# Reordering the per-batch prologue of the state-space layer: B/C convolution, segment-sum bank assignment, and the C·B Gram product with its masked copy

A Trainium2 kernel in raw Bass, reviewed for correctness before it was run.

## The reference

~~~python
import numpy as np
import jax
import jax.numpy as jnp
def _softmax(x, axis=-1):
    return jax.nn.softmax(x, axis=axis)
def _gelu(x):
    return jax.nn.gelu(x, approximate=True)
def _silu(x):
    return jax.nn.silu(x)
def _sigmoid(x):
    return jax.nn.sigmoid(x)
def _layernorm(x, axis=-1, eps=1e-05):
    m = jnp.mean(x, axis=axis, keepdims=True)
    v = jnp.var(x, axis=axis, keepdims=True)
    return (x - m) / jnp.sqrt(v + eps)
def _scatter_add(tgt, idx, src, axis=0):
    return tgt.at[idx].add(src)
def _segment_sum(src, seg, n):
    return jax.ops.segment_sum(src, seg, n)
kernel_name = 'mk_adaln_d1_jaxref_r8_3d2d8e'
def setup_inputs(seed: int=0):
    np.random.seed(seed)
    _w = jnp.asarray
    def _L0_attn_setup():
        import jax, jax.numpy as jnp
        import numpy as np
        B_, S_, E_ = (1, 256, 256)
        NH, P_, N_, G_, K_, CS = (64, 64, 128, 1, 4, 32)
        INTER = NH * P_
        CONV_DIM = INTER + 2 * G_ * N_
        PROJ = INTER + CONV_DIM + NH
        EPS = 1e-05
        def segsum(x):
            L = x.shape[-1]
            i = jnp.arange(L)
            strict = i[:, None] > i[None, :]
            X = jnp.where(strict, x[..., :, None], 0.0)
            S = jnp.cumsum(X, axis=-2)
            return jnp.where(i[:, None] >= i[None, :], S, -jnp.inf)
        key = jax.random.key(seed)
        ks = jax.random.split(key, 6)
        return {'input_states': jax.random.normal(ks[0], (B_, S_, E_), dtype=jnp.float32), 'mask': jnp.ones((B_, 1, S_), dtype=jnp.int32), 'W_in': jax.random.normal(ks[1], (PROJ, E_), dtype=jnp.float32) * 0.02, 'conv_w': jax.random.normal(ks[2], (CONV_DIM, K_), dtype=jnp.float32) * 0.2, 'conv_b': jnp.zeros((CONV_DIM,), dtype=jnp.float32), 'dt_bias': jnp.ones((NH,), dtype=jnp.float32), 'A_log': jnp.log(jnp.arange(1, NH + 1, dtype=jnp.float32)), 'D': jnp.ones((NH,), dtype=jnp.float32), 'norm_w': jnp.ones((INTER,), dtype=jnp.float32), 'W_out': jax.random.normal(ks[3], (E_, INTER), dtype=jnp.float32) * 0.02}
    _L0_attn_in = _L0_attn_setup()
    def _L0_ffn_setup():
        import jax, jax.numpy as jnp
        import numpy as np
        B, S, H = (2, 64, 256)
        E, I, K = (64, 176, 6)
        NS = 2
        SH_I = I * NS
        key = jax.random.key(seed)
        ks = jax.random.split(key, 6)
        s = 0.02
        return {'hidden_states': jax.random.normal(ks[0], (B, S, H), jnp.float32), 'gate_w': jax.random.normal(ks[1], (E, H), jnp.float32) * s, 'experts_w1': jax.random.normal(ks[2], (E, I, H), jnp.float32) * s, 'experts_w2': jax.random.normal(ks[3], (E, H, I), jnp.float32) * s, 'shared_gate_up': jax.random.normal(ks[4], (2 * SH_I, H), jnp.float32) * s, 'shared_down': jax.random.normal(ks[5], (H, SH_I), jnp.float32) * s}
    _L0_ffn_in = _L0_ffn_setup()
    _L0_c = _w((lambda *s: np.random.randn(*s).astype(np.float32) * 0.05)(4, 256))
    _L0_wmod = _w((lambda *s: np.random.randn(*s).astype(np.float32) * 0.05)(256, 6 * 256) * 256 ** (-0.5))
    _d = {'L0_attn_input_states': _L0_attn_in['input_states'], 'L0_attn_mask': _L0_attn_in['mask'], 'L0_attn_W_in': _L0_attn_in['W_in'], 'L0_attn_conv_w': _L0_attn_in['conv_w'], 'L0_attn_conv_b': _L0_attn_in['conv_b'], 'L0_attn_dt_bias': _L0_attn_in['dt_bias'], 'L0_attn_A_log': _L0_attn_in['A_log'], 'L0_attn_D': _L0_attn_in['D'], 'L0_attn_norm_w': _L0_attn_in['norm_w'], 'L0_attn_W_out': _L0_attn_in['W_out'], 'L0_ffn_gate_w': _L0_ffn_in['gate_w'], 'L0_ffn_experts_w1': _L0_ffn_in['experts_w1'], 'L0_ffn_experts_w2': _L0_ffn_in['experts_w2'], 'L0_ffn_shared_gate_up': _L0_ffn_in['shared_gate_up'], 'L0_ffn_shared_down': _L0_ffn_in['shared_down'], 'L0_c': _L0_c, 'L0_wmod': _L0_wmod}
    _x0 = _d['L0_attn_input_states']
    _d['L0_attn_input_states'] = jax.random.normal(jax.random.fold_in(jax.random.key(seed), 1), (4, 512, 256), dtype=_x0.dtype)
    del _x0
    return _d
def reference(L0_attn_input_states, L0_attn_mask, L0_attn_W_in, L0_attn_conv_w, L0_attn_conv_b, L0_attn_dt_bias, L0_attn_A_log, L0_attn_D, L0_attn_norm_w, L0_attn_W_out, L0_ffn_gate_w, L0_ffn_experts_w1, L0_ffn_experts_w2, L0_ffn_shared_gate_up, L0_ffn_shared_down, L0_c, L0_wmod):
    def _L0_attn_ref(input_states, mask, W_in, conv_w, conv_b, dt_bias, A_log, D, norm_w, W_out):
        import jax, jax.numpy as jnp
        import numpy as np
        B_, S_, E_ = (1, 256, 256)
        NH, P_, N_, G_, K_, CS = (64, 64, 128, 1, 4, 32)
        INTER = NH * P_
        CONV_DIM = INTER + 2 * G_ * N_
        PROJ = INTER + CONV_DIM + NH
        EPS = 1e-05
        def segsum(x):
            L = x.shape[-1]
            i = jnp.arange(L)
            strict = i[:, None] > i[None, :]
            X = jnp.where(strict, x[..., :, None], 0.0)
            S = jnp.cumsum(X, axis=-2)
            return jnp.where(i[:, None] >= i[None, :], S, -jnp.inf)
        B, S, E = input_states.shape
        proj = input_states @ W_in.T
        gate = proj[..., :INTER]
        h_BC = proj[..., INTER:INTER + CONV_DIM]
        dt = proj[..., INTER + CONV_DIM:]
        xpad = jnp.pad(h_BC, ((0, 0), (K_ - 1, 0), (0, 0)))
        conv = conv_b
        for i in range(K_):
            conv = conv + xpad[:, i:i + S, :] * conv_w[:, i]
        h_BC = jax.nn.silu(conv)
        hidden = h_BC[..., :INTER]
        Bm = h_BC[..., INTER:INTER + G_ * N_]
        Cm = h_BC[..., INTER + G_ * N_:]
        A = -jnp.exp(A_log)
        dt = jnp.clip(jax.nn.softplus(dt + dt_bias), 0.0)
        Hs = hidden.reshape(B, S, NH, P_).astype(jnp.float32)
        Bm = jnp.tile(Bm.reshape(B, S, G_, N_).astype(jnp.float32), (1, 1, NH // G_, 1))
        Cm = jnp.tile(Cm.reshape(B, S, G_, N_).astype(jnp.float32), (1, 1, NH // G_, 1))
        D_resid = D[None, None, :, None] * Hs
        Hdt = Hs * dt[..., None]
        At = A * dt
        C_ = S // CS
        Hc = Hdt.reshape(B, C_, CS, NH, P_)
        Ac = At.reshape(B, C_, CS, NH)
        Bc = Bm.reshape(B, C_, CS, NH, N_)
        Cc = Cm.reshape(B, C_, CS, NH, N_)
        Ap = jnp.transpose(Ac, (0, 3, 1, 2))
        A_cum = jnp.cumsum(Ap, axis=-1)
        L_tri = jnp.exp(segsum(Ap))
        Gm = jnp.einsum('bclhn,bcshn->bclsh', Cc, Bc)
        M = Gm * jnp.transpose(L_tri, (0, 2, 3, 4, 1))
        Yd = jnp.einsum('bclsh,bcshp->bclhp', M, Hc)
        decay = jnp.exp(A_cum[..., -1:] - A_cum)
        Bd = Bc * jnp.transpose(decay, (0, 2, 3, 1))[..., None]
        states = jnp.einsum('bclhn,bclhp->bchpn', Bd, Hc)
        Sd = jnp.transpose(jnp.exp(A_cum), (0, 2, 3, 1))
        Yoff = jnp.einsum('bclhn,bchpn->bclhp', Cc, states) * Sd[..., None]
        y = (Yd + Yoff).reshape(B, S, NH, P_) + D_resid
        y = y.reshape(B, S, INTER)
        yf = y.astype(jnp.float32) * jax.nn.silu(gate.astype(jnp.float32))
        var = jnp.mean(yf * yf, axis=-1, keepdims=True)
        yn = norm_w * (yf * jax.lax.rsqrt(var + EPS))
        return yn @ W_out.T
    def _L0_ffn_ref(hidden_states, gate_w, experts_w1, experts_w2, shared_gate_up, shared_down):
        import jax, jax.numpy as jnp
        import numpy as np
        B, S, H = (2, 64, 256)
        E, I, K = (64, 176, 6)
        NS = 2
        SH_I = I * NS
        orig_shape = hidden_states.shape
        x = hidden_states.reshape(-1, orig_shape[-1])
        router_logits = x @ gate_w.T
        probs = jax.nn.softmax(router_logits, axis=-1)
        topk_w, topk_idx = jax.lax.top_k(probs, K)
        topk_w = topk_w / jnp.sum(topk_w, axis=-1, keepdims=True)
        combine = jnp.sum(jax.nn.one_hot(topk_idx, E, dtype=x.dtype) * topk_w[..., None], axis=1)
        h = jax.nn.silu(jnp.einsum('th,eih->tei', x, experts_w1))
        y = jnp.einsum('tei,ehi->teh', h, experts_w2)
        routed_out = jnp.einsum('teh,te->th', y, combine)
        gu = x @ shared_gate_up.T
        g, u = jnp.split(gu, 2, axis=-1)
        shared_out = jax.nn.silu(g) * u @ shared_down.T
        return (routed_out + shared_out).reshape(orig_shape)
    x = L0_attn_input_states
    mod = (_silu(L0_c) @ L0_wmod).reshape(L0_c.shape[0], 6, 1, -1)
    sa, ca, ga, sb, cb, gb = (mod[:, 0], mod[:, 1], mod[:, 2], mod[:, 3], mod[:, 4], mod[:, 5])
    ga = (2 * (ga >= 0) - 1) * jnp.maximum(jnp.abs(ga), 0.25)
    gb = (2 * (gb >= 0) - 1) * jnp.maximum(jnp.abs(gb), 0.25)
    h = _layernorm(x, axis=-1) * (1 + ca) + sa
    x = x + ga * _L0_attn_ref(h, L0_attn_mask, L0_attn_W_in, L0_attn_conv_w, L0_attn_conv_b, L0_attn_dt_bias, L0_attn_A_log, L0_attn_D, L0_attn_norm_w, L0_attn_W_out)
    h = _layernorm(x, axis=-1) * (1 + cb) + sb
    x = x + gb * _L0_ffn_ref(h, L0_ffn_gate_w, L0_ffn_experts_w1, L0_ffn_experts_w2, L0_ffn_shared_gate_up, L0_ffn_shared_down)
    return x
_drawn_inputs = setup_inputs
def setup_inputs(seed=0):
    import zlib
    import numpy as np
    out = dict(_drawn_inputs(seed))
    spreads = {'L0_attn_conv_b': (0.0, 0.1),
     'L0_attn_dt_bias': (1.0, 0.6),
     'L0_attn_D': (1.0, 0.2),
     'L0_attn_norm_w': (1.0, 0.2)}
    factors = {'L0_attn_A_log': 8.0,
     'L0_ffn_gate_w': 8.0,
     'L0_ffn_experts_w1': 8.0,
     'L0_ffn_experts_w2': 8.0,
     'L0_ffn_shared_gate_up': 8.0,
     'L0_ffn_shared_down': 8.0}
    for name, (base, spread) in spreads.items():
        noise = np.random.default_rng([zlib.crc32(name.encode()), seed]).standard_normal(out[name].shape)
        drawn = base * np.exp(spread * noise) if base else spread * noise
        out[name] = jnp.asarray(drawn.astype(out[name].dtype))
    for name, factor in factors.items():
        out[name] = (out[name] * factor).astype(out[name].dtype)
    return out
~~~

## The kernel before

This version passed the check below.

Parts that the change does not touch are left out, as marked.

~~~python
from contextlib import ExitStack
import numpy as np
import concourse.bass as bass
from concourse import mybir
P = 128
F32 = mybir.dt.float32
F32R = mybir.dt.float32r
U32 = mybir.dt.uint32
ALU = mybir.AluOpType
ACT = mybir.ActivationFunctionType
AX_X = mybir.AxisListType.X
BATCH, SEQ, EMB = 4, 512, 256
HEADS, HEAD_DIM, STATE, TAPS, CHUNK = 64, 64, 128, 4, 32
INTER = HEADS * HEAD_DIM
EXPERTS, EXP_INNER, TOP_K = 64, 176, 6
SHARED_INNER = 2 * EXP_INNER
EPS = 1e-5
TOKENS = BATCH * SEQ
KE = EMB // P
TILES = SEQ // P
PAIRS = INTER // P
CPT = P // CHUNK
SEG = HEADS * CHUNK
SEG_UNIT = 2 * SEQ
UNITS_PER_TILE = SEG // SEG_UNIT
HPU = SEG_UNIT // CHUNK
IN_COLS = 2 * KE * P
NW_AT, D_AT, TAP_AT = 0, 1, 2
SCALARS = TAP_AT + TAPS + 1
W1_COLS = KE * EXP_INNER
IHALF = EXP_INNER // 2
ECOLS = W1_COLS + 2 * EMB
HALVES = 2
BPH = BATCH // HALVES
SH_CHUNKS = -(-SHARED_INNER // P)
UNITS = SH_CHUNKS * BPH
GTILES = TOKENS // P
ETILES = (TOKENS * TOP_K) // P + EXPERTS
EROWS = ETILES * P
DEEP = 4
ZERO_COLS = EROWS * EMB // (BATCH * PAIRS // 2 * P)
TINY = -1.0
# ... lines 43 to 49 left out
def routing_constants():
    k = np.arange(P)
    return np.concatenate([k[:, None] < k[None, :], (k[:, None] <= k[None, :])[:, :EXPERTS],
                           np.tile(np.arange(ETILES), (P, 1)), np.tile(np.arange(GTILES) * P, (P, 1))], 1).astype(np.float32)
def program(nc, x_t, in_w, out_w, scalars, bc_w, bc_conv, dt_w, dt_bias, a_log, c_t, mod_w, gate_w, shared_w,
            shared_d, expert_w, const, route_const, grouped, outputs, out_t):
    ctx = ExitStack()
    with ctx:
        def sem(name):
            return ctx.enter_context(nc.semaphore(name))
        START = {"wi_lo": 2, "wo_lo": 2, "gate": 2, "y_done": 2, "out_mm": 2, "y_sq": 2, "y_hi": 2, "attn_res": 1,
# ... lines 61 to 65 left out
        def sb(name, shape, dt=F32, on=ctx):
            return on.enter_context(nc.sbuf_tensor(name, shape, dt))
        CONSTS = 4 * P + 2 * CHUNK
# ... lines 69 to 97 left out
        RC = P + EXPERTS + ETILES + GTILES
# ... lines 99 to 204 left out
        bank = [ctx.enter_context(nc.psum_tensor(f"bank{i}", [P, SEQ], F32)) for i in range(8)]
# ... lines 206 to 212 left out
        S = {}
# ... lines 214 to 235 left out
        SETUP = 7 * 16
# ... lines 237 to 300 left out
        def _(pe):
# ... lines 302 to 306 left out
            def norm(phase):
# ... lines 308 to 316 left out
                for b in range(BATCH):
# ... lines 318 to 331 left out
                    for t in range(TILES):
                        i = mm(p_rstd[r % 2][:, t * P:(t + 1) * P], ones, rdiag[:, r % 2, t, :], start=True, stop=True)
                    i.then_inc(S["rstd_mm"], 1)
            def slot(b, j, par, do_in=True, do_mid=True, do_out="mid"):
                g = b * PAIRS + j
                x = bass.ds(b * SEQ, SEQ)
                if do_in:
                    pe.wait_ge(S["wi_lo"], START["wi_lo"] + g + 1)
                    pe.wait_ge(S["taps"], START["taps"] + (TAPS - 1) * g)
                    for k in range(KE):
                        w = slice((KE + k) * P, (KE + k + 1) * P)
                        i = split_mm(p_hid[:, :], wi_hi[:, par, w], wi_lo[:, par, w], h_hi[:, k, x], h_lo[:, k, x],
                                     k == 0, k == KE - 1)
                    i.then_inc(S["hid"], 1)
                if do_mid:
                    q = 1 - par
                    pe.wait_ge(S["silu_x"], g)
# ... lines 349 to 352 left out
                if do_in:
                    pe.wait_ge(S["silu_g"], START["silu_g"] + g)
                    for k in range(KE):
                        w = slice(k * P, (k + 1) * P)
                        i = split_mm(p_gate[:, :], wi_hi[:, par, w], wi_lo[:, par, w], h_hi[:, k, x], h_lo[:, k, x],
                                     k == 0, k == KE - 1)
                    i.then_inc(S["gate"], 1)
                if do_mid:
                    pe.wait_ge(S["xt_done"], START["xt_done"] + g)
                    pe.wait_ge(S["m_done"], g)
                    pe.wait_ge(S["y_skip"], START["y_skip"] + g - 1)
                    for t in range(TILES):
                        for hd in range(2):
                            i = mm(p_y[:, t * P:(t + 1) * P], xt[:, t, hd * HEAD_DIM:hd * HEAD_DIM + P], m[:, t, hd, :],
                                   start=hd == 0, stop=hd == 1)
                    i.then_inc(S["ssm"], 1)
                if do_out:
                    pe.wait_ge(S["y_lo"], g - 1)
                    pe.wait_ge(S["wo_lo"], START["wo_lo"] + g - 1)
                    for k in range(KE):
                        w = slice(k * P, (k + 1) * P)
                        i = split_mm(p_out[k][:, :], wo_hi[:, par, w], wo_lo[:, par, w], y_hi[:, par, :], y_lo[:, par, :],
                                     do_out == "first", do_out == "last")
                    i.then_inc(S["out_mm"], 1)
            pe.wait_ge(S["mod_in"], 3 * 16)
            pe.wait_ge(S["silu_c"], 1)
            for n in range(6 * KE):
                for k in range(KE):
                    i = mm(p_out[0][:, n * BATCH:(n + 1) * BATCH], modw[:, k, n * P:(n + 1) * P], cact[:, k, :],
                           start=k == 0, stop=k == KE - 1)
            i.then_inc(S["mod_mm"], 1)
            pe.wait_ge(S["x_in"], 16 * BATCH)
            norm(0)
            pe.wait_ge(S["setup_lo"], 3)
            pe.wait_ge(S["normed_lo"], BATCH * KE)
            with pe.Fori(0, BATCH) as b:
                x0 = b * SEQ
                pe.wait_ge(S["attn_res"], START["attn_res"] + b * KE)
                x = bass.ds(b * SEQ, SEQ)
                for p, hi, lo, done in ((p_turn, dtw_hi, dtw_lo, "dt_mm"), (p_hid, bcw_hi[:, 0], bcw_lo[:, 0], "bc_mm"),
                                        (p_gate, bcw_hi[:, 1], bcw_lo[:, 1], "bc_mm")):
                    for k in range(KE):
                        i = split_mm(p[:, :], hi[:, k, :], lo[:, k, :], h_hi[:, k, x], h_lo[:, k, x],
                                     k == 0, k == KE - 1)
                    i.then_inc(S[done], 1)
                pe.wait_ge(S["dt_plus"], b + 1)
                for t in range(TILES):
                    i = nc.tensor.transpose(p_y[:, t * P:(t + 1) * P], dt_head[:, t * P:(t + 1) * P], ident)
                i.then_inc(S["dt_turned"], 1)
                pe.wait_ge(S["bc_silu"], 2 * b + 2)
                for t in range(TILES):
                    i = mm(p_out[0][:, t * P:(t + 1) * P], bcf[:, 0, t * P:(t + 1) * P], bcf[:, 1, t * P:(t + 1) * P],
                           start=True, stop=True)
                i.then_inc(S["g_mm"], 1)
                with pe.Fori(0, TILES) as t:
                    for n in range(UNITS_PER_TILE):
                        r = (b * TILES + t) * UNITS_PER_TILE + n
                        pe.wait_ge(S["mov_lo"], r + 1)
                        for c in range(2):
                            pe.wait_ge(S["seg_exp"], START["seg_exp"] + 4 * r + 2 * c - 6)
                            col = slice(c * SEQ, (c + 1) * SEQ)
                            hi, lo = mov_hi[:, n, col], mov_lo[:, n, col]
                            heads = bass.ds(t * HEADS + n * HPU + c * (HPU // 2), HPU // 2)
                            mm(bank[4 * n + c][:, :], later_r, hi, start=True, stop=False)
                            mm(bank[4 * n + c][:, :], later_r, lo, start=False, stop=False)
                            mm(bank[4 * n + c][:, :], ident_r, mask_r[:, None, :].broadcast_to([P, HPU // 2, CHUNK]),
                               start=False, stop=True).then_inc(S["seg_mm"], 1)
                            mm(bank[4 * n + 2 + c][:, :], same_r, hi, start=True, stop=False)
                            mm(bank[4 * n + 2 + c][:, :], same_r, lo, start=False, stop=False)
                            for part_ in (at_hi, at_lo):
                                a = part_[:, :, :].rearrange("p t h -> p (t h)")[:, heads]
                                i = mm(bank[4 * n + 2 + c][:, :], later_r, a[:, :, None].broadcast_to([P, HPU // 2, CHUNK]),
                                       start=False, stop=part_ is at_lo)
                            i.then_inc(S["seg_mm"], 1)
                pe.wait_ge(S["seg_exp"], START["seg_exp"] + 4 * (b + 1) * TILES * UNITS_PER_TILE)
                pe.wait_ge(S["g_done"], 2 * (b + 1))
                slot(b, 0, 0, do_mid=False, do_out="")
                slot(b, 1, 1, do_out="")
                slot(b, 2, 0, do_out="first")
                slot(b, 3, 1)
                with pe.Fori(2, PAIRS // 2) as jj:
                    slot(b, 2 * jj, 0)
                    slot(b, 2 * jj + 1, 1)
                slot(b, PAIRS, 0, do_in=False)
                slot(b, PAIRS + 1, 1, do_in=False, do_mid=False, do_out="last")
                pe.wait_ge(S["ssq_done"], START["ssq_done"] + (b + 1) * PAIRS)
                for t in range(TILES):
                    i = mm(p_hid[:, 8 * t:8 * t + 8], ssq[:, t * P:(t + 1) * P], ones[:, 0:8], start=True, stop=True)
                i.then_inc(S["ssq_mm"], 1)
                pe.wait_ge(S["ssq_wide"], b + 1)
                for t in range(TILES):
                    i = mm(p_gate[:, t * P:(t + 1) * P], ones, rinv_diag[:, t * P:(t + 1) * P], start=True, stop=True)
                i.then_inc(S["rinv_mm"], 1)
            pe.wait_ge(S["attn_res"], START["attn_res"] + BATCH * KE)
            norm(1)
            for b in range(BATCH):
                pe.wait_ge(S["normed_lo"], (BATCH + b + 1) * KE)
                for t in range(TILES):
                    g = b * TILES + t
                    x = slice(g * P, (g + 1) * P)
                    for k in range(KE):
                        i = split_mm(p_logit[g // 8][:, (g % 8) * EXPERTS:(g % 8 + 1) * EXPERTS], h_hi[:, k, x], h_lo[:, k, x],
                                     gatew_hi[:, k, :], gatew_lo[:, k, :], k == 0, k == KE - 1)
            i.then_inc(S["logit"], 1)
            for b in range(BATCH):
                if b >= 1:
                    pe.wait_ge(S["h_copied"], b)
                for t in range(TILES):
                    x = slice(b * SEQ + t * P, b * SEQ + (t + 1) * P)
                    for k in range(KE):
                        o = p_turned[t // 2][:, (t % 2) * EMB + k * P:(t % 2) * EMB + (k + 1) * P]
                        mm(o, h_hi[:, k, x], ident_r, start=True, stop=False)
                        i = mm(o, h_lo[:, k, x], ident_r, start=False, stop=True)
                i.then_inc(S["h_turned"], 1)
            pe.wait_ge(S["taken"], 1)
            pe.wait_ge(S["sum8"], 2)
            for g in (7, 15):
                i = mm(p_count[0:EXPERTS, 0:8], sum8[:, g, :], ones[:, 0:8], start=g == 7, stop=g == 15)
            i.then_inc(S["count_mm"], 1)
            pe.wait_ge(S["earlier"], 3)
            for n in range(2):
                o = p_rank[n][:, :].rearrange("p (t e) -> p t e", t=8)
                mm(o, before_r[:, :], taken_r[:, 8 * n:8 * n + 8, :], start=True, stop=False)
                i = mm(o, ones[:, :], earlier[:, 8 * n:8 * n + 8, :], start=False, stop=True)
            i.then_inc(S["rank_mm"], 1)
            pe.wait_ge(S["tiles_done"], 1)
            mm(p_offset[:, 0:EXPERTS], tiles_row[0:EXPERTS, :], before[0:EXPERTS, 0:EXPERTS], start=True, stop=True)
            mm(p_offset[0:EXPERTS, EXPERTS:EXPERTS + 8], upto_e[0:EXPERTS, :], tiles_row[0:EXPERTS, 0:8],
               start=True, stop=True).then_inc(S["offset_mm"], 1)
            pe.wait_ge(S["passed"], 1)
            mm(p_owner[:, 0:ETILES], ones[0:EXPERTS, :], passed[0:EXPERTS, :], start=True, stop=True)\
                .then_inc(S["owner_mm"], 1)
            pe.wait_ge(S["setup_lo"], 5)
            pe.wait_ge(S["h_copied"], BATCH)
            pe.wait_ge(S["owners"], 1)
            def down(u, w_hi, w_lo, rows, q, first=False, last=False):
                hi, lo = hw_hi[0:rows, q, :], hw_lo[0:rows, q, :]
                pe.wait_ge(S["hw_hi"], START["hw_hi"] + u + 1)
                for k in range(KE):
                    w = slice(k * P, (k + 1) * P)
                    mm(p_moe[q * KE + k][:, :], w_hi[0:rows, w], hi, start=first, stop=False)
                    mm(p_moe[q * KE + k][:, :], w_lo[0:rows, w], hi, start=False, stop=False)
                pe.wait_ge(S["weighted"], START["weighted"] + u + 1)
                for k in range(KE):
                    i = mm(p_moe[q * KE + k][:, :], w_hi[0:rows, k * P:(k + 1) * P], lo, start=False, stop=last)
                i.then_inc(S["expert_mm"], 1)
            with pe.Fori(0, HALVES) as hf:
# ... lines 500 to 517 left out
                SU = SH_CHUNKS * BPH
# ... lines 519 to 542 left out
            def second(n, r):
# ... lines 544 to 552 left out
                i.then_inc(S["second_mm"], 1)
            def step(n, r, before_it=True, ahead=True):
                if ahead:
                    turn(n + (r + 2) // DEEP, (r + 2) % DEEP)
# ... lines 557 to 580 left out
        def _(act):
# ... lines 582 to 584 left out
            act.wait_ge(S["mod_in"], 3 * 16)
            f(cact[:, :, :], cvec[:, :, :], ACT.Silu).then_inc(S["silu_c"], 1)
            f(consts_r[:, :], consts[:, 0:3 * P + 2 * CHUNK], ACT.Identity).then_inc(S["consts_cast"], 1)
            act.wait_ge(S["setup"], SETUP)
            for dst, src in ((dtw_hi, dtw), (bcw_hi, bcw), (gatew_hi, gatew)):
                high(dst[:], src[:]).then_inc(S["setup_hi"], 1)
            f(aexp[:, :], alog[:, :], ACT.Exp).then_inc(S["aneg_exp"], 1)
            def norm(phase):
                def square(b):
# ... lines 594 to 615 left out
            def take_in(b, j, par):
# ... lines 617 to 619 left out
                high(wi_hi[:, par, :], wi[:, par, :]).then_inc(S["wi_hi"], 1)
            def slot(b, j, par, do_in=True, next_in=True, take_out=True, finish=True):
                g = b * PAIRS + j
                if finish:
# ... lines 624 to 627 left out
                if do_in:
                    def col(at_):
                        return scal[:, bass.ds(j, 1), at_:at_ + 1].rearrange("p a n -> p (a n)")
                    act.wait_ge(S["hid"], g + 1)
                    f(acc[:, par, :], p_hid[:, :], ACT.Identity, bias=col(TAP_AT + TAPS),
                      scale=col(TAP_AT + TAPS - 1)).then_inc(S["tap0"], 1)
                if finish:
                    act.wait_ge(S["ssq_done"], START["ssq_done"] + g - 2)
                    f(ysq[:, :], y[:, par, :], ACT.Square).then_inc(S["y_sq"], 1)
                if next_in:
                    take_in(b, j + 1, 1 - par)
                if do_in:
                    act.wait_ge(S["gate"], START["gate"] + g + 1)
                    f(gs[:, par, :], p_gate[:, :], ACT.Silu).then_inc(S["silu_g"], 1)
                    act.wait_ge(S["taps"], START["taps"] + (TAPS - 1) * (g + 1))
                    f(xf[:, par, :], acc[:, par, :], ACT.Silu).then_inc(S["silu_x"], 1)
                if take_out:
                    q = 1 - par
                    act.wait_ge(S[f"wo{q}"], 8 * (g - 1 - q) + 16)
                    act.wait_ge(S["out_mm"], START["out_mm"] + g - 2)
                    high(wo_hi[:, q, :], wo[:, q, :]).then_inc(S["wo_hi"], 1)
            act.wait_ge(S["mod_chain"], 10)
            norm(0)
            with act.Fori(0, BATCH) as b:
                act.wait_ge(S["z_done"], 2 * b + 2)
                f(zexp[:, :], zabs[:, :], ACT.Exp, scale=-1.0).then_inc(S["dt_exp"], 1)
                act.wait_ge(S["dt_exp"], b + 1)
                f(zln[:, :], zexp[:, :], ACT.Ln, bias=1.0).then_inc(S["dt_ln"], 1)
                for n, p in enumerate((p_hid, p_gate)):
                    act.wait_ge(S["bc_mm"], 2 * b + n + 1)
                    f(bcacc[:, n, :], p[:, :], ACT.Identity, bias=bcc[:, n, TAPS:TAPS + 1],
                      scale=bcc[:, n, TAPS - 1:TAPS]).then_inc(S["bc_tap0"], 1)
                act.wait_ge(S["at_done"], b + 1)
                high(at_hi[:, :, :], at[:, :, :]).then_inc(S["at_split_hi"], 1)
                act.wait_ge(S["bc_taps"], 2 * (TAPS - 1) * (b + 1))
                for n in range(2):
                    f(bcf[:, n, :], bcacc[:, n, :], ACT.Silu).then_inc(S["bc_silu"], 1)
                with act.Fori(0, TILES) as t:
                    for n in range(UNITS_PER_TILE):
                        r = (b * TILES + t) * UNITS_PER_TILE + n
                        act.wait_ge(S["seg_done"], START["seg_done"] + r - 1)
                        for c in range(2):
                            act.wait_ge(S["seg_mm"], START["seg_mm"] + 4 * r + 2 * c + 2)
                            f(e1[:, n, c * SEQ:(c + 1) * SEQ], bank[4 * n + c][:, :], ACT.Exp).then_inc(S["seg_exp"], 1)
                            f(e2[:, n, c * SEQ:(c + 1) * SEQ], bank[4 * n + 2 + c][:, :], ACT.Exp).then_inc(S["seg_exp"], 1)
                take_in(b, 0, 0)
                act.wait_ge(S["seg_done"], START["seg_done"] + (b + 1) * TILES * UNITS_PER_TILE)
                slot(b, 0, 0, take_out=False, finish=False)
                slot(b, 1, 1, finish=False)
                with act.Fori(1, PAIRS // 2 - 1) as jj:
                    slot(b, 2 * jj, 0)
                    slot(b, 2 * jj + 1, 1)
                slot(b, PAIRS - 2, 0)
                slot(b, PAIRS - 1, 1, next_in=False)
                slot(b, PAIRS, 0, do_in=False, next_in=False)
                slot(b, PAIRS + 1, 1, do_in=False, next_in=False, take_out=False)
                act.wait_ge(S["ssq_var"], b + 1)
                f(rms, ms, ACT.Sqrt).then_inc(S["ssq_std"], 1)
            act.wait_ge(S["attn_res"], START["attn_res"] + BATCH * KE)
            norm(1)
            act.wait_ge(S["ffn_in"], 3 * 16)
            act.wait_ge(S["setup_raw"], 3)
            f(before_r[:, :], before, ACT.Identity).then_inc(S["setup_hi"], 1)
            for dst, src in ((shw_hi, shw), (shd_hi, shd)):
                high(dst[:], src[:]).then_inc(S["setup_hi"], 1)
            act.wait_ge(S["lsub_done"], 2)
            f(lexp[:, :, :], lsub[:, :, :], ACT.Exp).then_inc(S["lexp_done"], 1)
            for b in range(BATCH):
                act.wait_ge(S["h_turned"], b + 1)
                for n in range(2):
                    i = f(ht[:, b * TILES + 2 * n:b * TILES + 2 * n + 2, :], p_turned[n][:, :].rearrange("p (t n) -> p t n", t=2),
                          ACT.Identity)
                i.then_inc(S["h_copied"], 1)
            def unit(u, q, rows=P):
                act.wait_ge(S["inner"], u + 1)
                act.wait_ge(S["weighted"], START["weighted"] + u - 1)
                f(hs[0:rows, q, :], p_inner[q][0:rows, :], ACT.Silu).then_inc(S["inner_silu"], 1)
                act.wait_ge(S["prod"], u + 1)
                act.wait_ge(S["expert_mm"], START["expert_mm"] + u - 1)
# ... lines 707 to 715 left out
            def rows_in(n, r):
# ... lines 717 to 719 left out
                high(xe_hi[:, r, :], p_x[r % 2][:, 0:EMB]).then_inc(S["x_hi"], 1)
            def step(n, r, ahead1=True, ahead=True):
                i_ = DEEP * n + r
                if ahead1:
# ... lines 724 to 727 left out
                act.wait_ge(S["first_mm"], START["first_mm"] + i_ + 1)
                f(hid[0:IHALF, r % 2, :], p_first[r % 2][0:IHALF, 0:2 * P], ACT.Silu).then_inc(S["hid_silu"], 1)
                act.wait_ge(S["second_mm"], START["second_mm"] + i_ - 1)
                act.wait_ge(S["hid_silu"], START["hid_silu"] + i_ + 1)
# ... lines 732 to 741 left out
        def _(dve):
            v = nc.vector
            def low(dst, src, hi):
                return v.tensor_tensor(dst, src, hi.bitcast(F32), ALU.subtract)
            for n, (name, credit) in enumerate(START.items()):
                v.memset(start[:, n:n + 1], 0.0).then_inc(S[name], credit)
            v.memset(zeros_out[:, :], 0.0).then_inc(S["zeros_set"], 1)
            dve.wait_ge(S["setup"], SETUP)
            dve.wait_ge(S["setup_hi"], 3)
            for dst, src, hi in ((dtw_lo, dtw, dtw_hi), (bcw_lo, bcw, bcw_hi), (gatew_lo, gatew, gatew_hi)):
                low(dst[:], src[:], hi[:]).then_inc(S["setup_lo"], 1)
            dve.wait_ge(S["mod_mm"], 1)
            v.tensor_copy(mod[:, :, :], p_out[0][:, 0:6 * KE * BATCH].rearrange("p (n b) -> p n b", b=BATCH))\
# ... lines 755 to 778 left out
            def norm(phase):
# ... lines 780 to 790 left out
                for b in range(BATCH):
# ... lines 792 to 804 left out
                    v.tensor_tensor(rdiag[:, r % 2], ident[:, None, :].broadcast_to([P, TILES, P]),
                                    rstd[:, r % 2, :, None].broadcast_to([P, TILES, P]), ALU.mult).then_inc(S["rstd_wide"], 1)
                    if b + 1 < BATCH:
                        centre(b + 1)
                    dve.wait_ge(S["rstd_mm"], r + 1)
                    dve.wait_ge(S["squared"], r + 1)
                    v.tensor_tensor(xc[:, r % 2], xc[:, r % 2], p_rstd[r % 2][:, None, :].broadcast_to([P, KE, SEQ]),
                                    ALU.mult).then_inc(S["xhat"], 1)
                split(BATCH - 1, phase)
# ... lines 814 to 819 left out
            def tap(d, dst, src, taps, done, base):
                if d > 1:
                    dve.wait_ge(S[done], START.get(done, 0) + base + d - 1)
                v.scalar_tensor_tensor(dst[:, d:], src[:, 0:SEQ - d], taps(TAPS - 1 - d), dst[:, d:],
                                       ALU.mult, ALU.add).then_inc(S[done], 1)
            def conv(dst, src, taps, done, base):
                for d in range(1, TAPS):
                    tap(d, dst, src, taps, done, base)
            def moving(b, t, n):
                r = (b * TILES + t) * UNITS_PER_TILE + n
                dve.wait_ge(S["seg_mm"], START["seg_mm"] + 4 * (r - 1))
                a = at[:, :, :].rearrange("p t h -> p (t h)")[:, bass.ds(t * HEADS + n * HPU, HPU)]
                v.tensor_tensor(mov_hi[:, n, :].rearrange("p (h l) -> p h l", l=CHUNK),
                                a[:, :, None].broadcast_to([P, HPU, CHUNK]),
                                upto[:, None, :].broadcast_to([P, HPU, CHUNK]), ALU.mult).then_inc(S["mov_hi"], 1)
            def segments(b, t, n):
                r = (b * TILES + t) * UNITS_PER_TILE + n
                dve.wait_ge(S["seg_exp"], START["seg_exp"] + 4 * (r + 1))
                J = PAIRS // UNITS_PER_TILE
                out = el[:, n * J:(n + 1) * J, bass.ds(t, 1), :, :].rearrange("p j a h l -> p j (a h l)")
                v.tensor_tensor(out, e1[:, n, :].rearrange("p (j n) -> p j n", j=J),
                                e2[:, n, :].rearrange("p (j n) -> p j n", j=J), ALU.add).then_inc(S["seg_done"], 1)
            def slot(b, j, par, do_in=True, do_mid=True, finish=True):
                g = b * PAIRS + j
                q = 1 - par
                def col(pair, at_):
                    return scal[:, bass.ds(pair, 1), at_:at_ + 1].rearrange("p a n -> p (a n)")
                if do_mid:
                    dve.wait_ge(S["ssm"], START["ssm"] + g - 1)
                    e = el[:, bass.ds(j - 1, 1), :, :, :].rearrange("p a t h l -> p (a t h) l")
                    v.tensor_tensor(m[:, :, :, :].rearrange("p t h (r l) -> p (t h) r l", l=CHUNK),
                                    e[:, :, None, :].broadcast_to([P, TILES * 2, CPT, CHUNK]),
                                    gmask[:, :, :, :].rearrange("p t h (r l) -> p (t h) r l", l=CHUNK), ALU.mult)\
                        .then_inc(S["m_done"], 1)
                    dve.wait_ge(S["turned"], g)
                    d = dt[:, :, bass.ds(2 * (j - 1), 2)]
                    v.tensor_tensor(xt[:, :, :].rearrange("p t (a n) -> p t a n", a=3)[:, :, 0:3:2, :],
                                    p_turn[:, :].rearrange("p (t a n) -> p t a n", t=TILES, a=2),
                                    d[:, :, :, None].broadcast_to([P, TILES, 2, HEAD_DIM]), ALU.mult)\
                        .then_inc(S["xt_done"], 1)
                if do_in:
                    dve.wait_ge(S["tap0"], g + 1)
                    tap(1, acc[:, par, :], p_hid, lambda n: col(j, TAP_AT + n), "taps", (TAPS - 1) * g)
                if finish:
                    dve.wait_ge(S["y_hi"], START["y_hi"] + g - 1)
                    dve.wait_ge(S["out_mm"], START["out_mm"] + g - 3)
                    v.scalar_tensor_tensor(y_lo[:, par, :], y[:, par, :], col(j - 2, NW_AT), y_hi[:, par, :].bitcast(F32),
                                           ALU.mult, ALU.subtract).then_inc(S["y_lo"], 1)
                if do_in:
                    for d in range(2, TAPS):
                        tap(d, acc[:, par, :], p_hid, lambda n: col(j, TAP_AT + n), "taps", (TAPS - 1) * g)
                if do_mid:
                    dve.wait_ge(S["ssm"], START["ssm"] + g)
                    v.scalar_tensor_tensor(yt[:, :], xf[:, q, :], col(j - 1, D_AT), p_y[:, :], ALU.mult, ALU.add)\
                        .then_inc(S["y_skip"], 1)
                    dve.wait_ge(S["y_skip"], START["y_skip"] + g)
                    dve.wait_ge(S["y_sq"], START["y_sq"] + g - 2)
                    v.tensor_tensor(y[:, q, :], yt[:, :], gs[:, q, :], ALU.mult).then_inc(S["y_done"], 1)
            norm(0)
            v.memset(xt[:, :, :], 0.0).then_inc(S["aneg_done"], 1)
            with dve.Fori(0, BATCH) as b:
                dve.wait_ge(S["dt_mm"], b + 1)
                v.tensor_scalar(z[:, :], p_turn[:, :], dtb[:, 0:1], None, ALU.add).then_inc(S["z_done"], 1)
                dve.wait_ge(S["z_done"], 2 * b + 1)
                v.scalar_tensor_tensor(zabs[:, :], z[:, :], -1.0, z[:, :], ALU.mult, ALU.max).then_inc(S["z_done"], 1)
                dve.wait_ge(S["dt_ln"], b + 1)
                v.scalar_tensor_tensor(dt_head[:, :], z[:, :], 0.0, zln[:, :], ALU.max, ALU.add)\
                    .then_inc(S["dt_plus"], 1)
                for n, p in enumerate((p_hid, p_gate)):
                    dve.wait_ge(S["bc_tap0"], 2 * b + n + 1)
                    conv(bcacc[:, n, :], p, lambda i, n=n: bcc[:, n, i:i + 1], "bc_taps", (TAPS - 1) * (2 * b + n))
                dve.wait_ge(S["dt_turned"], b + 1)
                v.tensor_copy(dt[:, :, :], p_y[:, :].rearrange("p (t h) -> p t h", t=TILES)[:, :, 0:HEADS])\
                    .then_inc(S["dt_done"], 1)
                dve.wait_ge(S["dt_done"], b + 1)
                v.tensor_tensor(at[:, :, :], dt[:, :, :], aneg[:, None, :].broadcast_to([P, TILES, HEADS]), ALU.mult)\
                    .then_inc(S["at_done"], 1)
                dve.wait_ge(S["at_split_hi"], b + 1)
                low(at_lo[:, :, :], at[:, :, :], at_hi[:, :, :]).then_inc(S["at_split_lo"], 1)
                dve.wait_ge(S["g_mm"], b + 1)
                for hd in range(2):
                    v.tensor_tensor(gmask[:, :, hd, :], p_out[0][:, :].rearrange("p (t l) -> p t l", t=TILES),
                                    same[:, None, :].broadcast_to([P, TILES, P]), ALU.mult).then_inc(S["g_done"], 1)
                moving(b, 0, 0)
                moving(b, 0, 1)
                with dve.Fori(0, TILES - 1) as t:
                    for n in range(UNITS_PER_TILE):
                        moving(b, t + 1, n)
                        segments(b, t, n)
                segments(b, TILES - 1, 0)
                segments(b, TILES - 1, 1)
                dve.wait_ge(S["seg_done"], START["seg_done"] + (b + 1) * TILES * UNITS_PER_TILE)
                slot(b, 0, 0, do_mid=False, finish=False)
                slot(b, 1, 1, finish=False)
                with dve.Fori(1, PAIRS // 2) as jj:
                    slot(b, 2 * jj, 0)
                    slot(b, 2 * jj + 1, 1)
                slot(b, PAIRS, 0, do_in=False)
                slot(b, PAIRS + 1, 1, do_in=False, do_mid=False)
                dve.wait_ge(S["ssq_mm"], START["ssq_mm"] + b + 1)
                v.tensor_scalar(ms, by_token(p_hid), 1.0 / INTER, EPS, ALU.mult, ALU.add).then_inc(S["ssq_var"], 1)
                dve.wait_ge(S["ssq_std"], b + 1)
                v.reciprocal(rinv, rms).then_inc(S["ssq_inv"], 1)
                dve.wait_ge(S["ssq_inv"], b + 1)
                v.tensor_tensor(rinv_diag.rearrange("p (t n) -> p t n", t=TILES), ident[:, None, :].broadcast_to([P, TILES, P]),
                                rinv[:, :, None].broadcast_to([P, TILES, P]), ALU.mult).then_inc(S["ssq_wide"], 1)
                dve.wait_ge(S["out_mm"], START["out_mm"] + (b + 1) * PAIRS)
                for k in range(KE):
                    v.tensor_scalar(attn[:, k, :], p_out[k][:, :], modcol(2, k, b), None, ALU.mult)\
                        .then_inc(S["attn_scaled"], 1)
                dve.wait_ge(S["rinv_mm"], b + 1)
                dve.wait_ge(S["attn_scaled"], (2 * b + 1) * KE)
                for k in range(KE):
                    v.tensor_tensor(attn[:, k, :], attn[:, k, :], p_gate[:, :], ALU.mult).then_inc(S["attn_scaled"], 1)
                dve.wait_ge(S["attn_scaled"], (2 * b + 2) * KE)
                for k in range(KE):
                    xs = x_all[:, k, bass.ds(b * SEQ, SEQ)]
                    v.tensor_tensor(xs, attn[:, k, :], xs, ALU.add)\
# ... lines 938 to 941 left out
            dve.wait_ge(S["setup_hi"], 6)
            for dst, src, hi in ((shw_lo, shw, shw_hi), (shd_lo, shd, shd_hi)):
                low(dst[:], src[:], hi[:]).then_inc(S["setup_lo"], 1)
            chain = [0]
            def step(i):
# ... lines 947 to 949 left out
            def wide(a):
                return a[:, :, None].broadcast_to([P, GTILES, EXPERTS])
            dve.wait_ge(S["logit"], 1)
            logits = [p[:, :].rearrange("p (t e) -> p t e", t=8) for p in p_logit]
# ... lines 954 to 956 left out
            for n in range(2):
                v.tensor_tensor(lsub[:, 8 * n:8 * n + 8, :], logits[n],
                                lmax[:, 8 * n:8 * n + 8, None].broadcast_to([P, 8, EXPERTS]), ALU.subtract)\
                    .then_inc(S["lsub_done"], 1)
            dve.wait_ge(S["lexp_done"], 1)
# ... lines 962 to 1053 left out
            def row_out(n, r):
# ... lines 1055 to 1057 left out
                v.tensor_copy(y_rows[:, r, :], p_row[r % 2][:, 0:EMB]).then_inc(S["row_done"], 1)
            def step(n, r, before_it=True, ahead=True, ahead2=True):
                if ahead2:
                    rows_in(n + (r + 2) // DEEP, (r + 2) % DEEP)
# ... lines 1062 to 1099 left out
        def _(pool):
            g_ = nc.gpsimd
            def low(dst, src, hi):
                return g_.tensor_tensor(dst, src, hi.bitcast(F32), ALU.subtract)
            def take_in(b, j, par):
                g = b * PAIRS + j
                pool.wait_ge(S["wi_hi"], g + 1)
                low(wi_lo[:, par, :], wi[:, par, :], wi_hi[:, par, :]).then_inc(S["wi_lo"], 1)
            def slot(b, j, par, next_in=True, take_out=True, finish=True):
                g = b * PAIRS + j
                if finish:
# ... lines 1111 to 1156 left out
            def send(g, use, par):
# ... lines 1158 to 1160 left out
                g_.tensor_tensor(h_send[:, par, :].rearrange("p (k n) -> p k n", k=KE), h_tile.rearrange("p (k n) -> p k n", k=KE),
                                 ones[:, None, :].broadcast_to([P, KE, P]), ALU.mult).then_inc(S["row_at"], 1)
                row_numbers(g, par)
                pool.wait_ge(S["row_at"], 3 * g + 2)
# ... lines 1165 to 1173 left out
            def load_rows(n, h):
                pool.wait_ge(S["x_turned"], START["x_turned"] + DEEP * n + 2 * h - 2)
                pool.dma_start(x_rows[:, 2 * h:2 * h + 2, :], tile_pair(grouped_rows, n, h)).then_inc(S[f"x_in{h}"], 16)
            def take(n, r, more=True):
                pool.wait_ge(S["w_hi"], DEEP * n + r + 1)
                w = slice(0, W1_COLS)
# ... lines 1180 to 1204 left out
def kernel(L0_attn_input_states, L0_attn_mask, L0_attn_W_in, L0_attn_conv_w, L0_attn_conv_b, L0_attn_dt_bias,
# ... lines 1206 to 1246 left out
    args = [nc.dram_tensor(n, a.shape, F32, kind="ExternalInput").ap() for n, a in arrays.items()]
    out = nc.dram_tensor("out_t", (P, KE, TOKENS), F32, kind="ExternalOutput").ap()
    grouped = nc.dram_tensor("grouped", (EROWS * EMB,), F32).ap()
    outputs = nc.dram_tensor("outputs", (EROWS, EMB), F32).ap()
# ... lines 1251 to 1254 left out
~~~

## The change

The change shortens the serial prologue of each batch. The segment units swap PSUM halves, so the first unit can start in banks 4 to 7 while the B/C convolution still reads its projections in the other half. The convolution moves behind the first two `moving` calls, and the B/C silu moves behind the segment exponentials. The Gram matmul and its masked copy `gmask` move behind slot 0, just before the first slot that uses them.

~~~diff
--- before.py
+++ after.py
@@ -398,37 +398,39 @@
                 pe.wait_ge(S["dt_plus"], b + 1)
                 for t in range(TILES):
                     i = nc.tensor.transpose(p_y[:, t * P:(t + 1) * P], dt_head[:, t * P:(t + 1) * P], ident)
                 i.then_inc(S["dt_turned"], 1)
-                pe.wait_ge(S["bc_silu"], 2 * b + 2)
-                for t in range(TILES):
-                    i = mm(p_out[0][:, t * P:(t + 1) * P], bcf[:, 0, t * P:(t + 1) * P], bcf[:, 1, t * P:(t + 1) * P],
-                           start=True, stop=True)
-                i.then_inc(S["g_mm"], 1)
                 with pe.Fori(0, TILES) as t:
                     for n in range(UNITS_PER_TILE):
                         r = (b * TILES + t) * UNITS_PER_TILE + n
+                        if n == 1:
+                            pe.wait_ge(S["bc_taps"], 2 * (TAPS - 1) * (b + 1))
                         pe.wait_ge(S["mov_lo"], r + 1)
                         for c in range(2):
                             pe.wait_ge(S["seg_exp"], START["seg_exp"] + 4 * r + 2 * c - 6)
                             col = slice(c * SEQ, (c + 1) * SEQ)
                             hi, lo = mov_hi[:, n, col], mov_lo[:, n, col]
                             heads = bass.ds(t * HEADS + n * HPU + c * (HPU // 2), HPU // 2)
-                            mm(bank[4 * n + c][:, :], later_r, hi, start=True, stop=False)
-                            mm(bank[4 * n + c][:, :], later_r, lo, start=False, stop=False)
-                            mm(bank[4 * n + c][:, :], ident_r, mask_r[:, None, :].broadcast_to([P, HPU // 2, CHUNK]),
+                            mm(bank[4 * (1 - n) + c][:, :], later_r, hi, start=True, stop=False)
+                            mm(bank[4 * (1 - n) + c][:, :], later_r, lo, start=False, stop=False)
+                            mm(bank[4 * (1 - n) + c][:, :], ident_r, mask_r[:, None, :].broadcast_to([P, HPU // 2, CHUNK]),
                                start=False, stop=True).then_inc(S["seg_mm"], 1)
-                            mm(bank[4 * n + 2 + c][:, :], same_r, hi, start=True, stop=False)
-                            mm(bank[4 * n + 2 + c][:, :], same_r, lo, start=False, stop=False)
+                            mm(bank[4 * (1 - n) + 2 + c][:, :], same_r, hi, start=True, stop=False)
+                            mm(bank[4 * (1 - n) + 2 + c][:, :], same_r, lo, start=False, stop=False)
                             for part_ in (at_hi, at_lo):
                                 a = part_[:, :, :].rearrange("p t h -> p (t h)")[:, heads]
-                                i = mm(bank[4 * n + 2 + c][:, :], later_r, a[:, :, None].broadcast_to([P, HPU // 2, CHUNK]),
+                                i = mm(bank[4 * (1 - n) + 2 + c][:, :], later_r, a[:, :, None].broadcast_to([P, HPU // 2, CHUNK]),
                                        start=False, stop=part_ is at_lo)
                             i.then_inc(S["seg_mm"], 1)
                 pe.wait_ge(S["seg_exp"], START["seg_exp"] + 4 * (b + 1) * TILES * UNITS_PER_TILE)
+                slot(b, 0, 0, do_mid=False, do_out="")
+                pe.wait_ge(S["bc_silu"], 2 * b + 2)
+                for t in range(TILES):
+                    i = mm(p_out[0][:, t * P:(t + 1) * P], bcf[:, 0, t * P:(t + 1) * P], bcf[:, 1, t * P:(t + 1) * P],
+                           start=True, stop=True)
+                i.then_inc(S["g_mm"], 1)
+                slot(b, 1, 1, do_out="")
                 pe.wait_ge(S["g_done"], 2 * (b + 1))
-                slot(b, 0, 0, do_mid=False, do_out="")
-                slot(b, 1, 1, do_out="")
                 slot(b, 2, 0, do_out="first")
                 slot(b, 3, 1)
                 with pe.Fori(2, PAIRS // 2) as jj:
                     slot(b, 2 * jj, 0)
@@ -658,20 +660,20 @@
                     f(bcacc[:, n, :], p[:, :], ACT.Identity, bias=bcc[:, n, TAPS:TAPS + 1],
                       scale=bcc[:, n, TAPS - 1:TAPS]).then_inc(S["bc_tap0"], 1)
                 act.wait_ge(S["at_done"], b + 1)
                 high(at_hi[:, :, :], at[:, :, :]).then_inc(S["at_split_hi"], 1)
-                act.wait_ge(S["bc_taps"], 2 * (TAPS - 1) * (b + 1))
-                for n in range(2):
-                    f(bcf[:, n, :], bcacc[:, n, :], ACT.Silu).then_inc(S["bc_silu"], 1)
                 with act.Fori(0, TILES) as t:
                     for n in range(UNITS_PER_TILE):
                         r = (b * TILES + t) * UNITS_PER_TILE + n
                         act.wait_ge(S["seg_done"], START["seg_done"] + r - 1)
                         for c in range(2):
                             act.wait_ge(S["seg_mm"], START["seg_mm"] + 4 * r + 2 * c + 2)
-                            f(e1[:, n, c * SEQ:(c + 1) * SEQ], bank[4 * n + c][:, :], ACT.Exp).then_inc(S["seg_exp"], 1)
-                            f(e2[:, n, c * SEQ:(c + 1) * SEQ], bank[4 * n + 2 + c][:, :], ACT.Exp).then_inc(S["seg_exp"], 1)
+                            f(e1[:, n, c * SEQ:(c + 1) * SEQ], bank[4 * (1 - n) + c][:, :], ACT.Exp).then_inc(S["seg_exp"], 1)
+                            f(e2[:, n, c * SEQ:(c + 1) * SEQ], bank[4 * (1 - n) + 2 + c][:, :], ACT.Exp).then_inc(S["seg_exp"], 1)
                 take_in(b, 0, 0)
+                act.wait_ge(S["bc_taps"], 2 * (TAPS - 1) * (b + 1))
+                for n in range(2):
+                    f(bcf[:, n, :], bcacc[:, n, :], ACT.Silu).then_inc(S["bc_silu"], 1)
                 act.wait_ge(S["seg_done"], START["seg_done"] + (b + 1) * TILES * UNITS_PER_TILE)
                 slot(b, 0, 0, take_out=False, finish=False)
                 slot(b, 1, 1, finish=False)
                 with act.Fori(1, PAIRS // 2 - 1) as jj:
@@ -884,33 +886,33 @@
                 v.scalar_tensor_tensor(zabs[:, :], z[:, :], -1.0, z[:, :], ALU.mult, ALU.max).then_inc(S["z_done"], 1)
                 dve.wait_ge(S["dt_ln"], b + 1)
                 v.scalar_tensor_tensor(dt_head[:, :], z[:, :], 0.0, zln[:, :], ALU.max, ALU.add)\
                     .then_inc(S["dt_plus"], 1)
-                for n, p in enumerate((p_hid, p_gate)):
-                    dve.wait_ge(S["bc_tap0"], 2 * b + n + 1)
-                    conv(bcacc[:, n, :], p, lambda i, n=n: bcc[:, n, i:i + 1], "bc_taps", (TAPS - 1) * (2 * b + n))
                 dve.wait_ge(S["dt_turned"], b + 1)
                 v.tensor_copy(dt[:, :, :], p_y[:, :].rearrange("p (t h) -> p t h", t=TILES)[:, :, 0:HEADS])\
                     .then_inc(S["dt_done"], 1)
                 dve.wait_ge(S["dt_done"], b + 1)
                 v.tensor_tensor(at[:, :, :], dt[:, :, :], aneg[:, None, :].broadcast_to([P, TILES, HEADS]), ALU.mult)\
                     .then_inc(S["at_done"], 1)
                 dve.wait_ge(S["at_split_hi"], b + 1)
                 low(at_lo[:, :, :], at[:, :, :], at_hi[:, :, :]).then_inc(S["at_split_lo"], 1)
-                dve.wait_ge(S["g_mm"], b + 1)
-                for hd in range(2):
-                    v.tensor_tensor(gmask[:, :, hd, :], p_out[0][:, :].rearrange("p (t l) -> p t l", t=TILES),
-                                    same[:, None, :].broadcast_to([P, TILES, P]), ALU.mult).then_inc(S["g_done"], 1)
                 moving(b, 0, 0)
                 moving(b, 0, 1)
+                for n, p in enumerate((p_hid, p_gate)):
+                    dve.wait_ge(S["bc_tap0"], 2 * b + n + 1)
+                    conv(bcacc[:, n, :], p, lambda i, n=n: bcc[:, n, i:i + 1], "bc_taps", (TAPS - 1) * (2 * b + n))
                 with dve.Fori(0, TILES - 1) as t:
                     for n in range(UNITS_PER_TILE):
                         moving(b, t + 1, n)
                         segments(b, t, n)
                 segments(b, TILES - 1, 0)
                 segments(b, TILES - 1, 1)
                 dve.wait_ge(S["seg_done"], START["seg_done"] + (b + 1) * TILES * UNITS_PER_TILE)
                 slot(b, 0, 0, do_mid=False, finish=False)
+                dve.wait_ge(S["g_mm"], b + 1)
+                for hd in range(2):
+                    v.tensor_tensor(gmask[:, :, hd, :], p_out[0][:, :].rearrange("p (t l) -> p t l", t=TILES),
+                                    same[:, None, :].broadcast_to([P, TILES, P]), ALU.mult).then_inc(S["g_done"], 1)
                 slot(b, 1, 1, finish=False)
                 with dve.Fori(1, PAIRS // 2) as jj:
                     slot(b, 2 * jj, 0)
                     slot(b, 2 * jj + 1, 1)
~~~

## The check

The check is the build for the chip, then a run in the instruction-level simulator with its race detector on. The run must end, and the outputs must be finite and agree with the reference within bounds. The ways it can end:

A. it passes
B. a data race: two accesses to the same memory (SBUF, PSUM or DRAM) that nothing orders, a PSUM bank conflict among them
C. a semaphore race: a wait that different increments can meet, or an increment or clear that is not ordered with a wait and can change what the wait sees
D. deadlock or hang: instructions wait on each other for ever, whether the build finds the cycle, the simulator stops, or the run times out
E. NaN or inf turns up in an output or on the way
F. wrong values: finite, but they differ from the reference by more than the check allows
G. a read of memory that was never written or still holds another tile's data, or an access out of bounds
H. the build refuses the kernel: no space, an operand or instruction that the hardware rules do not allow, or a check of the builder such as low-precision accumulation
I. the chip stops the program with an error

## The review, before the run

**Segment banks.** Unit n now writes `bank[4 * (1 - n) + c]` and `bank[4 * (1 - n) + 2 + c]`, and ACT reads the same expressions. Reuse is still two units apart. The last exponential of unit r-2 at column c brings the count to 4(r-2)+2c+2 = 4r+2c-6, which is the unchanged wait. Safe.

**p_hid and p_gate under the convolution.** DVE taps now read them after `moving(b, 0, 1)`, while PE may already run unit n=0. PE holds n=1 on `bc_taps >= 2*(TAPS-1)*(b+1)`, which is 6 per batch and matches 2×3 increments. This needs both tensors in banks 0 to 3. The alias lines are left out, but the guard only makes sense with that layout. ACT's `bc_tap0` reads precede the taps.

**Other tenants of banks 4 to 7.** `p_turn`, which lies in banks 0 to 3, is read by the z add, and PE waits on `dt_plus`. `p_y`, also in banks 0 to 3, is read by the `dt` copy, then `dt_done`, `at`, `mov_hi` and `mov_lo`, which PE awaits. `p_out` from the previous batch is covered by `attn_res`. Safe.

**p_out[0] for the Gram product.** PE writes it after the full `seg_exp` wait and after `bc_silu >= 2b+2`. DVE reads it after `g_mm`. PE waits for `g_done` before `slot(b, 2, 0, do_out="first")` overwrites it. Slots 0 and 1 run without `do_out`. Safe.

**Deadlock.**
- DVE reaches the convolution without needing unit 0. `moving(b, 0, 1)` waits for `seg_mm` of 4·8b, which belongs to earlier batches.
- ACT passes `at_split_hi` and the exponentials without `bc_taps`. PE's n=1 gets `bc_taps` from DVE.
- ACT issues `bc_silu` before its slot 0, so PE's `g_mm` is reachable. DVE finishes slot 0's taps before waiting for `g_mm`.
- No cycle found.

**gmask, same-engine read after write.** This place deserves the least trust. DVE now runs:

`v.tensor_tensor(gmask[:, :, hd, :], ...).then_inc(S["g_done"], 1)` twice, then `slot(b, 1, 1, finish=False)`.

That slot starts with `do_mid`. Its first instruction after `dve.wait_ge(S["ssm"], START["ssm"] + g - 1)` is the multiply into `m`, which reads all of `gmask`.

With g = b·PAIRS+1, the wait asks for START + b·PAIRS. PE adds PAIRS counts of `ssm` per batch, so the previous batch already met it. For b=0 the initial credit meets it. It says nothing about the two `gmask` writes just issued. DVE never waits for `g_done`; only PE does, one slot later.

Before the change, the writes stood ahead of the segments. `dve.wait_ge(S["seg_done"], START["seg_done"] + (b + 1) * TILES * UNITS_PER_TILE)` then waited on a later DVE instruction, so it covered `gmask` too. That wait is now ahead of the `gmask` writes.

The kernel guards such pairs elsewhere on one engine: `z_done` between `z` and `zabs`, `dt_done` before `at`, `y_skip` before `y`, and `S[done]` between taps. The Trainium skill's VectorE page says the drain does not make a same-engine read after write safe without a semaphore. The hd=1 write stands directly in front of its reader, so a race detector should report `gmask`.

**Other buffers.** `bcf` is written after the taps and read after `bc_silu`. `mov_hi` reuse is still gated by `4 * (r - 1)`. `at` reaches `moving` through `at_split_hi`. `el` keeps its `seg_done` wait.

**Semaphores, build and numerics.** Each moved increment keeps its engine and per-batch count. Shapes and dtypes are unchanged, and the arithmetic is only moved.

Chances: A 0.13, B 0.78, C 0.02, D 0.03, E 0.01, F 0.01, G 0.01, H 0.01, I 0.00.

Forecast: B

## The result

The version failed with a data race.

~~~text
RaceCondition: Single-core race (core 0)
READ(gmask) without proper synchronization with prior op WRITE(gmask) which is DVE instruction #120, but this READ is only synchronized with DVE instructions through #118.
Prior Instruction I-2941 : DVE TensorTensor wait:S[g_mm]>=R[DVE_tmp_2764] out=[dt.float32@gmask_set:[[1024, 128], [256, 4], [1, 128]]] in=[dt.float32@bank4_set:[[512, 128], [1, 512]], dt.float32@consts_set+256:[[576, 128], [0, 4], [1, 128]]] op=AluOpType.mult  update:S[g_done]++1
Current Instruction I-2944 : DVE TensorTensor wait:S[ssm]>=R[DVE_tmp_2926] out=[dt.float32@m_set:[[1024, 128], [1, 1024]]] in=[dt.float32@el_set:[[8192, 128], [32, 8], [0, 4], [1, 32]], dt.float32@gmask_set:[[1024, 128], [1, 1024]]] op=AluOpType.mult  update:S[m_done]++1
~~~

## The repair

A later version passed the same check. Against the failing version:

~~~diff
--- before.py
+++ after.py
@@ -906,18 +906,19 @@
                         segments(b, t, n)
                 segments(b, TILES - 1, 0)
                 segments(b, TILES - 1, 1)
                 dve.wait_ge(S["seg_done"], START["seg_done"] + (b + 1) * TILES * UNITS_PER_TILE)
                 slot(b, 0, 0, do_mid=False, finish=False)
                 dve.wait_ge(S["g_mm"], b + 1)
                 for hd in range(2):
                     v.tensor_tensor(gmask[:, :, hd, :], p_out[0][:, :].rearrange("p (t l) -> p t l", t=TILES),
                                     same[:, None, :].broadcast_to([P, TILES, P]), ALU.mult).then_inc(S["g_done"], 1)
+                dve.wait_ge(S["g_done"], 2 * (b + 1))
                 slot(b, 1, 1, finish=False)
                 with dve.Fori(1, PAIRS // 2) as jj:
                     slot(b, 2 * jj, 0)
                     slot(b, 2 * jj + 1, 1)
                 slot(b, PAIRS, 0, do_in=False)
                 slot(b, PAIRS + 1, 1, do_in=False, do_mid=False)
                 dve.wait_ge(S["ssq_mm"], START["ssq_mm"] + b + 1)
                 v.tensor_scalar(ms, by_token(p_hid), 1.0 / INTER, EPS, ALU.mult, ALU.add).then_inc(S["ssq_var"], 1)
                 dve.wait_ge(S["ssq_std"], b + 1)
~~~

## Why

**The fault.** Two DVE instructions write `gmask`, and a later DVE instruction reads it with no wait between them on the writes. After the change DVE runs, in code order:

1. `slot(b, 0, 0, do_mid=False, finish=False)`, which issues only three taps, d = 1, 2, 3.
2. `dve.wait_ge(S["g_mm"], b + 1)` and the two multiplies into `gmask[:, :, hd, :]`, each with `.then_inc(S["g_done"], 1)`.
3. `slot(b, 1, 1, finish=False)`, whose first instruction multiplies `el` by `gmask` into `m`.

The only wait between the `gmask` writes and that multiply is `dve.wait_ge(S["ssm"], START["ssm"] + g - 1)`. With g = b·PAIRS + 1 it asks for START + b·PAIRS. PE increments `ssm` once in each slot with `do_mid`, j = 1 to PAIRS, so 32 times per batch. The starting credit and the earlier batches already meet the value, so the wait says nothing about the `gmask` writes of this batch.

**The numbers in the message.** The read is synchronised through DVE #118, and the write is #120. For d above 1, tap d waits for `base + d - 1` of its semaphore beyond the starting credit, so tap 3 waits for tap 2. Counted in code order, tap 2 is #118, tap 3 is #119 and the hd=0 write is #120. The prior record fits this: it carries the `g_mm` wait, and its `gmask_set` output has no offset, which is hd=0. The hd=1 write follows it and is just as uncovered. The assignment of numbers is a count from the code; the tool does not print tap names.

**Why the earlier version passed.** At least two things covered the writes there.
- The `gmask` multiplies stood before `moving` and `segments`. The wait `dve.wait_ge(S["seg_done"], START["seg_done"] + (b + 1) * TILES * UNITS_PER_TILE)` named later DVE instructions and so reached past `gmask`.
- PE waited for `g_done` before its slot 0. That slot's `hid` leads through ACT's `tap0` to DVE's first tap.

The change puts the writes after the first wait. It also moves PE's `g_done` wait behind `slot(b, 1, 1, do_out="")`. PE's wait still protects `p_out[0]`, whose bank appears in the message as `bank4_set`, before `slot(b, 2, 0, do_out="first")` overwrites it. It does not hold DVE's read in slot 1.

**The repair.** It is one line, `dve.wait_ge(S["g_done"], 2 * (b + 1))`, between the writes and slot 1. Each batch adds two to `g_done`, so the value is reached only when both writes of the present batch are complete. This cures the ordering: it waits on the completion of the very producers. It cannot block for ever, because both increments belong to DVE instructions issued before it.

**What is not involved.** The swapped banks, the `bc_taps` wait on PE, the later silu and the later convolution remain unchanged in the version that passed.

**Not settled.** No run shows whether values would have been wrong. The message does not name the trip of b.

## On a chip

The missing order is real, but whether it would do harm on a chip is not shown. The Trainium skill's "VectorE: DVE Perf Modes" says the drain between VectorE instructions does not make a same-engine read after write safe, and reports stale reads of a writer's last columns when the reader follows directly, which is how the hd=1 write and the `m` multiply stand. That measured reader took the tail at once, whereas by the code's layout this one reaches the tail of `gmask` only near the end of its stream, and one instruction already lies between the hd=0 write and the read, so the values might well come out right (not run).

## The review in hindsight

The review named the right buffer, pair of instructions and letter. The deciding step was working out the `ssm` wait with g = b·PAIRS + 1 and finding it already met by the previous batch, together with the observation that the `seg_done` wait "is now ahead of the `gmask` writes".

Its sentence "The hd=1 write stands directly in front of its reader, so a race detector should report `gmask`" holds. The record printed has no offset on `gmask_set` and carries the `g_mm` wait, so it names the hd=0 write. Both writes were unordered with the read.

One small gap remains: it named only one of the covers that were lost. PE's `g_done` wait formerly preceded its slot 0, and so reached DVE through `hid` and `tap0`.

## What to carry to other kernels

When a producer is moved later in one engine's own stream, list every wait that used to fall between it and its reader, and check whether a wait on some later instruction of the same engine had been covering it. Program order on VectorE does not by itself make a read after write safe, for the race detector or by the skill page. Work out the value of each remaining wait before the reader: one that earlier trips or a starting credit already satisfy says nothing about a write of the present trip. If a completion semaphore exists only for another engine, the producing engine may now need to wait on it as well.
